# PSUM bank layout and hand-off semaphores of the DLRM tower: shared transpose/lookup banks, two-bank id spread, per-bank signals for the id transposes and the MLP

A Trainium2 kernel in raw Bass, reviewed for correctness before it was run.

## The reference

~~~python
import numpy as np
import jax
import jax.numpy as jnp
def _softmax(x, axis=-1):
    return jax.nn.softmax(x, axis=axis)
def _gelu(x):
    return jax.nn.gelu(x, approximate=True)
def _silu(x):
    return jax.nn.silu(x)
def _sigmoid(x):
    return jax.nn.sigmoid(x)
def _layernorm(x, axis=-1, eps=1e-05):
    m = jnp.mean(x, axis=axis, keepdims=True)
    v = jnp.var(x, axis=axis, keepdims=True)
    return (x - m) / jnp.sqrt(v + eps)
def _scatter_add(tgt, idx, src, axis=0):
    return tgt.at[idx].add(src)
def _segment_sum(src, seg, n):
    return jax.ops.segment_sum(src, seg, n)
kernel_name = 'mk_dlrm_tower_d1_rec_r8_31a26a'
def setup_inputs(seed: int=0):
    np.random.seed(seed)
    _w = jnp.asarray
    def _rec_inputs():
        import jax
        import jax.numpy as jnp
        _tk = jax.random.key(seed)
        ids = jnp.stack([jax.random.randint(jax.random.fold_in(_tk, 200 + f), (2048,), 0, v, jnp.int32) for f, v in enumerate([12500, 12500, 1000, 1250, 12500, 12500, 1000, 1000, 1250, 12500, 1000, 125000, 12500, 12500, 1250, 12500, 1000, 12500, 1250, 1000, 1000, 1000, 1000, 1000, 1000, 1000])], axis=1)
        tbl_0 = 0.05 * jax.random.normal(jax.random.fold_in(_tk, 500 + 0), (12500, 128), jnp.float32)
        tbl_1 = 0.05 * jax.random.normal(jax.random.fold_in(_tk, 500 + 1), (12500, 128), jnp.float32)
        tbl_2 = 0.05 * jax.random.normal(jax.random.fold_in(_tk, 500 + 2), (1000, 128), jnp.float32)
        tbl_3 = 0.05 * jax.random.normal(jax.random.fold_in(_tk, 500 + 3), (1250, 128), jnp.float32)
        tbl_4 = 0.05 * jax.random.normal(jax.random.fold_in(_tk, 500 + 4), (12500, 128), jnp.float32)
        tbl_5 = 0.05 * jax.random.normal(jax.random.fold_in(_tk, 500 + 5), (12500, 128), jnp.float32)
        tbl_6 = 0.05 * jax.random.normal(jax.random.fold_in(_tk, 500 + 6), (1000, 128), jnp.float32)
        tbl_7 = 0.05 * jax.random.normal(jax.random.fold_in(_tk, 500 + 7), (1000, 128), jnp.float32)
        tbl_8 = 0.05 * jax.random.normal(jax.random.fold_in(_tk, 500 + 8), (1250, 128), jnp.float32)
        tbl_9 = 0.05 * jax.random.normal(jax.random.fold_in(_tk, 500 + 9), (12500, 128), jnp.float32)
        tbl_10 = 0.05 * jax.random.normal(jax.random.fold_in(_tk, 500 + 10), (1000, 128), jnp.float32)
        tbl_11 = 0.05 * jax.random.normal(jax.random.fold_in(_tk, 500 + 11), (125000, 128), jnp.float32)
        tbl_12 = 0.05 * jax.random.normal(jax.random.fold_in(_tk, 500 + 12), (12500, 128), jnp.float32)
        tbl_13 = 0.05 * jax.random.normal(jax.random.fold_in(_tk, 500 + 13), (12500, 128), jnp.float32)
        tbl_14 = 0.05 * jax.random.normal(jax.random.fold_in(_tk, 500 + 14), (1250, 128), jnp.float32)
        tbl_15 = 0.05 * jax.random.normal(jax.random.fold_in(_tk, 500 + 15), (12500, 128), jnp.float32)
        tbl_16 = 0.05 * jax.random.normal(jax.random.fold_in(_tk, 500 + 16), (1000, 128), jnp.float32)
        tbl_17 = 0.05 * jax.random.normal(jax.random.fold_in(_tk, 500 + 17), (12500, 128), jnp.float32)
        tbl_18 = 0.05 * jax.random.normal(jax.random.fold_in(_tk, 500 + 18), (1250, 128), jnp.float32)
        tbl_19 = 0.05 * jax.random.normal(jax.random.fold_in(_tk, 500 + 19), (1000, 128), jnp.float32)
        tbl_20 = 0.05 * jax.random.normal(jax.random.fold_in(_tk, 500 + 20), (1000, 128), jnp.float32)
        tbl_21 = 0.05 * jax.random.normal(jax.random.fold_in(_tk, 500 + 21), (1000, 128), jnp.float32)
        tbl_22 = 0.05 * jax.random.normal(jax.random.fold_in(_tk, 500 + 22), (1000, 128), jnp.float32)
        tbl_23 = 0.05 * jax.random.normal(jax.random.fold_in(_tk, 500 + 23), (1000, 128), jnp.float32)
        tbl_24 = 0.05 * jax.random.normal(jax.random.fold_in(_tk, 500 + 24), (1000, 128), jnp.float32)
        tbl_25 = 0.05 * jax.random.normal(jax.random.fold_in(_tk, 500 + 25), (1000, 128), jnp.float32)
        _rk = jax.random.fold_in(_tk, 7)
        r_dense = -0.000520686 + 1.00062 * jax.random.normal(jax.random.fold_in(_rk, 101), (2048, 128), jnp.float32)
        W_top1 = 0.0456912 * jax.random.normal(jax.random.fold_in(_tk, 801), (479, 512), jnp.float32)
        W_top2 = 0.0441942 * jax.random.normal(jax.random.fold_in(_tk, 802), (512, 256), jnp.float32)
        W_top3 = 0.0625 * jax.random.normal(jax.random.fold_in(_tk, 803), (256, 1), jnp.float32)
        b_top1 = jnp.zeros((512,), jnp.float32)
        b_top2 = jnp.zeros((256,), jnp.float32)
        return (r_dense, ids, tbl_0, tbl_1, tbl_2, tbl_3, tbl_4, tbl_5, tbl_6, tbl_7, tbl_8, tbl_9, tbl_10, tbl_11, tbl_12, tbl_13, tbl_14, tbl_15, tbl_16, tbl_17, tbl_18, tbl_19, tbl_20, tbl_21, tbl_22, tbl_23, tbl_24, tbl_25, W_top1, b_top1, W_top2, b_top2, W_top3)
    r_dense, ids, tbl_0, tbl_1, tbl_2, tbl_3, tbl_4, tbl_5, tbl_6, tbl_7, tbl_8, tbl_9, tbl_10, tbl_11, tbl_12, tbl_13, tbl_14, tbl_15, tbl_16, tbl_17, tbl_18, tbl_19, tbl_20, tbl_21, tbl_22, tbl_23, tbl_24, tbl_25, W_top1, b_top1, W_top2, b_top2, W_top3 = _rec_inputs()
    def _L0_rec_setup():
        import jax, jax.numpy as jnp
        import numpy as np
        B, NUM_EMBS, D = (2048, 26, 128)
        key = jax.random.key(seed)
        k1, k2 = jax.random.split(key)
        dense = jax.random.normal(k1, (B, D), dtype=jnp.float32)
        embs = jax.random.normal(k2, (B, NUM_EMBS, D), dtype=jnp.float32)
        return {'dense': dense, 'embs': embs}
    _L0_rec_all = _L0_rec_setup()
    _L0_rec_in = {k: v for k, v in _L0_rec_all.items() if k in ()}
    del _L0_rec_all
    return {'r_dense': r_dense, 'ids': ids, 'tbl_0': tbl_0, 'tbl_1': tbl_1, 'tbl_2': tbl_2, 'tbl_3': tbl_3, 'tbl_4': tbl_4, 'tbl_5': tbl_5, 'tbl_6': tbl_6, 'tbl_7': tbl_7, 'tbl_8': tbl_8, 'tbl_9': tbl_9, 'tbl_10': tbl_10, 'tbl_11': tbl_11, 'tbl_12': tbl_12, 'tbl_13': tbl_13, 'tbl_14': tbl_14, 'tbl_15': tbl_15, 'tbl_16': tbl_16, 'tbl_17': tbl_17, 'tbl_18': tbl_18, 'tbl_19': tbl_19, 'tbl_20': tbl_20, 'tbl_21': tbl_21, 'tbl_22': tbl_22, 'tbl_23': tbl_23, 'tbl_24': tbl_24, 'tbl_25': tbl_25, 'W_top1': W_top1, 'b_top1': b_top1, 'W_top2': W_top2, 'b_top2': b_top2, 'W_top3': W_top3}
def reference(r_dense, ids, tbl_0, tbl_1, tbl_2, tbl_3, tbl_4, tbl_5, tbl_6, tbl_7, tbl_8, tbl_9, tbl_10, tbl_11, tbl_12, tbl_13, tbl_14, tbl_15, tbl_16, tbl_17, tbl_18, tbl_19, tbl_20, tbl_21, tbl_22, tbl_23, tbl_24, tbl_25, W_top1, b_top1, W_top2, b_top2, W_top3):
    import jax
    import jax.numpy as jnp
    def _L0_rec_ref(dense, embs):
        import jax, jax.numpy as jnp
        import numpy as np
        B, NUM_EMBS, D = (2048, 26, 128)
        T = jnp.concatenate([dense[:, None, :], embs], axis=1)
        N = T.shape[1]
        Z = jnp.einsum('bnd,bmd->bnm', T, T)
        iu0, iu1 = jnp.triu_indices(N, k=1)
        return Z[:, iu0, iu1]
    e = jnp.stack([tbl_0[ids[:, 0]], tbl_1[ids[:, 1]], tbl_2[ids[:, 2]], tbl_3[ids[:, 3]], tbl_4[ids[:, 4]], tbl_5[ids[:, 5]], tbl_6[ids[:, 6]], tbl_7[ids[:, 7]], tbl_8[ids[:, 8]], tbl_9[ids[:, 9]], tbl_10[ids[:, 10]], tbl_11[ids[:, 11]], tbl_12[ids[:, 12]], tbl_13[ids[:, 13]], tbl_14[ids[:, 14]], tbl_15[ids[:, 15]], tbl_16[ids[:, 16]], tbl_17[ids[:, 17]], tbl_18[ids[:, 18]], tbl_19[ids[:, 19]], tbl_20[ids[:, 20]], tbl_21[ids[:, 21]], tbl_22[ids[:, 22]], tbl_23[ids[:, 23]], tbl_24[ids[:, 24]], tbl_25[ids[:, 25]]], axis=1)
    z = _L0_rec_ref(r_dense, e)
    z = z.reshape(z.shape[0], -1)
    h = jnp.concatenate([z, r_dense], axis=1)
    h = jnp.maximum(h @ W_top1 + b_top1, 0.0)
    h = jnp.maximum(h @ W_top2 + b_top2, 0.0)
    y = h @ W_top3
    return y
_drawn_inputs = setup_inputs
def setup_inputs(seed=0):
    import zlib
    import numpy as np
    out = dict(_drawn_inputs(seed))
    spreads = {'b_top1': (0.0, 0.1), 'b_top2': (0.0, 0.1)}
    factors = {}
    for name, (base, spread) in spreads.items():
        noise = np.random.default_rng([zlib.crc32(name.encode()), seed]).standard_normal(out[name].shape)
        drawn = base * np.exp(spread * noise) if base else spread * noise
        out[name] = jnp.asarray(drawn.astype(out[name].dtype))
    for name, factor in factors.items():
        out[name] = (out[name] * factor).astype(out[name].dtype)
    return out
~~~

## The kernel before

This version failed with a data race:

~~~text
PsumBankConflict: PSUM bank conflict (core 0): Activation READ(mlp_ps) and the earlier PE WRITE(mlp_ps) both use PSUM bank 6, partitions 0-31, and nothing orders them: the earlier instruction is PE instruction #4 and engine Activation is only synchronized with PE instructions through #2. Two engines may not access one 2048-byte PSUM bank within the same 32-partition quadrant at the same time, reads included and whether or not their bytes overlap (here partitions 0-127 on PE and 0-7 on Activation): the bank is one single-ported RAM per partition and the hardware does not arbitrate. On trn2 the NEFF runs to completion and NRT reports TRAINIUM_NC_ERROR_TYPE_PSUM_COLLISION (NRT_EXEC_COMPLETED_WITH_ERR, code 1004), a colliding read can return corrupted data and a colliding Activation or DVE write is mostly dropped; measured for every pairing of a PE write, an Activation read or write and a DVE read or write in one block, clean across quadrants and across banks. Order the two with a semaphore wait, or put them on different banks. (neuron-cc's scheduler fences such pairs, in a pass concourse does not run; Tile serializes the accesses to each PSUM bank.)
Prior Instruction I-1212 :  PE Matmult out=[dt.float32@mlp_ps_set+384:[[1024, 128], [1, 128]]] in=[dt.float32@ident_set:[[128, 128], [1, 128]], dt.float32@ids_hot_set+24:[[248, 128], [1, 128]]] start_tensor_calc=True stop_tensor_calc=True is_transpose=True tile_size=(128, 128) tile_position=(0, 0)  update:S[ids_turned]++1
[cut]
~~~

~~~python
from contextlib import ExitStack
import concourse.bass as bass
from concourse import mybir
F32 = mybir.dt.float32
F32R = mybir.dt.float32r
F16 = mybir.dt.float16
I32 = mybir.dt.int32
U32 = mybir.dt.uint32
ALU = mybir.AluOpType
ACT = mybir.ActivationFunctionType
P = 128
ONEHOT = 8
RAWS = 4
MAX_ROUND = 4
LOW_BITS = 12
def plan(table_rows):
    nt = len(table_rows)
    least = min(table_rows)
    small = [f for f in range(nt) if table_rows[f] == least]
    onehot = sorted(small[-(ONEHOT - 1):] + small[:1])
    runs = []
    for n in range(nt + 1):
        if n - 1 in onehot:
            continue
        if runs and runs[-1][-1] == n - 1 and len(runs[-1]) < MAX_ROUND:
            runs[-1].append(n)
        else:
            runs.append([n])
    return onehot, runs
def pair_weight_pieces(nv, half, per_chunk):
    def triu(n, m):
        return n * nv - n * (n + 1) // 2 + m - n - 1
    pieces = []
    for m in range(nv - 1):
        pieces.append((triu(m, m + 1), min(half, nv - 1 - m), m // per_chunk, m % per_chunk * half, 1))
    for n in range(half):
        m = nv - half + n
        while m < nv:
            cnt = min(nv - m, per_chunk - m % per_chunk)
            pieces.append((triu(n, m), cnt, m // per_chunk, m % per_chunk * half + n + nv - m - 1, half - 1))
            m += cnt
    return pieces
def dlrm_tower(nc, r_dense, ids, tables, W1, b1, W2, b2, W3, out):
    B, NT = ids.shape
    D = r_dense.shape[1]
    F1, F2 = W1.shape[1], W2.shape[1]
    NV = NT + 1
    HALF = (NV - 1) // 2
    PAIRS = NV * HALF
    TILES = B // P
    UNITS = TILES // 2
    Q = 2 * P
    NJ, NI = 4, P // 4
    HI = NI // 2
    F1C, F2C = F1 // P, F2 // P
    PC = -(-PAIRS // P)
    MC = NV // PC
    KP = MC * HALF
    WIDE = NV + HALF
    onehot, rounds = plan([t.shape[0] for t in tables])
    NR = len(rounds)
    flat = [n for r in rounds for n in r]
    place = {n: i for i, n in enumerate(flat)}
    V = tables[onehot[0]].shape[0]
    CH = 8
    VP = V // CH
    assert VP * CH == V and VP <= P and V <= 2048 and D == P and UNITS % 2 == 0 and NR % 2 == 1
    assert NV % 2 == 1 and MC * PC == NV and KP <= P and HI * NV <= 512
    w1_pieces = pair_weight_pieces(NV, HALF, MC)
    SHUFFLED = 16 * NJ * PC
    WEIGHTS = 16 * (len(w1_pieces) + 5)
    dots = nc.dram_tensor("dots", (2, NJ, NI * WIDE * Q // NJ), F32, kind="Internal").ap()
    with ExitStack() as ctx:
        def sb(name, shape, dt):
            return ctx.enter_context(nc.sbuf_tensor(name, shape, dt))
        def psum(name, shape, dt):
            return ctx.enter_context(nc.psum_tensor(name, shape, dt))
        def sem(name):
            return ctx.enter_context(nc.semaphore(name))
        T = sb("T", [P, 2, Q, NV], F32)
        tab_hi = sb("tab_hi", [P, ONEHOT, CH, D], F32R)
        tab_lo = sb("tab_lo", [P, ONEHOT, CH, D], F32R)
        hot = sb("hot", [P, 2, CH, Q], F32R)
        rows = sb("rows", [P, 2, len(flat), D], F32)
        gram = sb("gram", [P, NV, Q // NJ], F32)
        pairs = sb("pairs", [P, PC, Q], F32)
        w1 = sb("w1", [P, PC + 1, F1], F32)
        w2 = sb("w2", [P, F1C, F2], F32)
        w3 = sb("w3", [P, F2C], F32)
        bias1 = sb("bias1", [P, F1C], F32)
        bias2 = sb("bias2", [P, F2C], F32)
        h1 = sb("h1", [P, F1C, Q], F32)
        h2 = sb("h2", [P, F2C, 2, P], F32)
        y = sb("y", [P, TILES], F32)
        ids_all = sb("ids_all", [P, TILES, NT], I32)
        ids_hot = sb("ids_hot", [P, ONEHOT * (TILES - 1) + P], F32)
        ids_t = sb("ids_t", [P, UNITS + 1, Q], F16)
        idx = sb("idx", [P, 4, NT], I32)
        ident = sb("ident", [P, P], F32)
        row_no = sb("row_no", [P, CH], F32)
        pick = sb("pick", [P, ONEHOT, P], F16)
        stage = T[:, 1].rearrange("p q n -> p (q n)")
        raw = [stage[:VP, i * CH * D:(i + 1) * CH * D] for i in range(RAWS)]
        top = [stage[:VP, (RAWS + i) * CH * D:(RAWS + i + 1) * CH * D] for i in range(2)]
        turn_ps = psum("turn_ps", [P, 2, 512], F32)
        hot_ps = psum("hot_ps", [P, 2, Q], F32)
        ids_ps = psum("ids_ps", [P, 2, Q], F32)
        gram_ps = psum("gram_ps", [P, 2, 512], F32)
        mlp_ps = psum("mlp_ps", [P, 2, 2, Q], F32)
        idx_landed = [sem(f"idx_landed{i}") for i in range(4)]
        dense_landed = [sem(f"dense_landed{i}") for i in range(2)]
        rows_landed = [[sem(f"rows_landed{i}_{r}") for r in range(NR)] for i in range(2)]
        ids_landed = sem("ids_landed")
        raw_landed = [sem(f"raw_landed{i}") for i in range(RAWS)]
        weights_landed = sem("weights_landed")
        dots_stored = sem("dots_stored")
        shuffled = sem("shuffled")
        stored = sem("stored")
        tiles_begun = sem("tiles_begun")
        ident_zero = sem("ident_zero")
        ident_ready = sem("ident_ready")
        pick_zero = sem("pick_zero")
        pick_ready = sem("pick_ready")
        row_no_ready = sem("row_no_ready")
        ids_hot_ready = sem("ids_hot_ready")
        ids_t_zero = sem("ids_t_zero")
        ids_turned = sem("ids_turned")
        ids_t_ready = sem("ids_t_ready")
        top_ready = sem("top_ready")
        hi_ready = sem("hi_ready")
        lo_ready = sem("lo_ready")
        ids_spread = sem("ids_spread")
        hot_ready = sem("hot_ready")
        hot_looked = sem("hot_looked")
        hot_evacuated = sem("hot_evacuated")
        turned = sem("turned")
        turn_free = sem("turn_free")
        gram_done = sem("gram_done")
        gram_free = sem("gram_free")
        l1_done = sem("l1_done")
        h1_ready = sem("h1_ready")
        l2_done = sem("l2_done")
        h2_ready = sem("h2_ready")
        l3_done = sem("l3_done")
        y_ready = sem("y_ready")
        ids_v = ids.rearrange("(p t) f -> p t f", p=P)
        dense_v = r_dense.rearrange("(p t) d -> p t d", p=P)
        T_tile = [[T[:, par].rearrange("p (j l i) n -> p l n j i", j=NJ, l=2)[:, l] for l in range(2)]
                  for par in range(2)]
        QJ = Q // NJ
        def tile_of(it, a, l):
            return 4 * it + 2 * a + l
        def ids_bank(u):
            bank = [mlp_ps[:, 0], mlp_ps[:, 1], hot_ps[:], ids_ps[:]][u // 2]
            return bank[:, u % 2]
        block = ctx.enter_context(nc.Block())
        @block.sync
        def _(sp):
            def load_idx(it, a, l):
                t, s = tile_of(it, a, l), (2 * a + l) % 4
                sp.dma_start(idx[:, s, :], ids_v[:, bass.ds(t, 1), :].rearrange("p a f -> p (a f)")
                             ).then_inc(idx_landed[s], 16)
            def load_dense(it, a, l):
                t = tile_of(it, a, l)
                sp.dma_start(rows[:, l, place[0], :], dense_v[:, bass.ds(t, 1), :].rearrange("p a d -> p (a d)")
                             ).then_inc(dense_landed[l], 16)
            def load_raw(k):
                if k >= RAWS:
                    sp.wait_ge(lo_ready, k - RAWS + 1)
                sp.dma_start(raw[k % RAWS], tables[onehot[k]].rearrange("(p c) d -> p (c d)", c=CH)
                             ).then_inc(raw_landed[k % RAWS], 16)
            def load_weights():
                for w_row, cnt, c, r, step in w1_pieces:
                    sp.dma_start(w1[r:r + step * (cnt - 1) + 1:step, c, :], W1[w_row:w_row + cnt, :]
                                 ).then_inc(weights_landed, 16)
                sp.dma_start(w1[:, PC, :], W1[PAIRS:PAIRS + D, :]).then_inc(weights_landed, 16)
                sp.dma_start(w2[:], W2.rearrange("(c p) f -> p c f", p=P)).then_inc(weights_landed, 16)
                with nc.allow_non_contiguous_dma(reason="a few hundred words"):
                    sp.dma_start(w3[:], W3.rearrange("(c p) o -> p (c o)", p=P)).then_inc(weights_landed, 16)
                    sp.dma_start(bias1[:], b1.rearrange("(c p) -> p c", p=P)).then_inc(weights_landed, 16)
                    sp.dma_start(bias2[:], b2.rearrange("(c p) -> p c", p=P)).then_inc(weights_landed, 16)
            def unit(it, a, last=False):
                if not last:
                    load_idx(it, a + 1, 0)
                for l in range(2):
                    if not last:
                        sp.wait_ge(turned, 2 * NR + NR * (tile_of(it, a, l) + 1))
                        load_dense(it, a + 1, l)
                        if l == 0:
                            load_idx(it, a + 1, 1)
                sp.wait_ge(gram_free, 2 + 4 * (2 * it + a + 1))
                rows_v = dots[a % 2].rearrange("j (m n i) -> (j m) n i", m=NI, n=WIDE)
                sp.dma_start(rows_v[:, 0:NV, :], gram[:]).then_inc(dots_stored, 16)
                sp.dma_start(rows_v[:, NV:WIDE, :], gram[:, 0:HALF]).then_inc(dots_stored, 16)
                sp.wait_ge(dots_stored, 32 * (2 * it + a + 1))
                for c in range(PC):
                    first, step = MC * c * WIDE + MC * c + 1, WIDE + 1
                    for j in range(NJ):
                        src = dots[a % 2, j, first * QJ:(first + MC * step) * QJ].rearrange("(m x) -> m x", m=MC)
                        sp.dma_start(pairs[0:KP, c, j * QJ:(j + 1) * QJ],
                                     src[:, 0:HALF * QJ].rearrange("m (k i) -> m k i", i=QJ)).then_inc(shuffled, 16)
            load_idx(0, 0, 0)
            sp.dma_start(ids_all[:], ids_v).then_inc(ids_landed, 16)
            load_raw(0)
            load_raw(1)
            load_idx(0, 0, 1)
            load_dense(0, 0, 0)
            load_dense(0, 0, 1)
            for k in range(2, ONEHOT):
                load_raw(k)
            load_weights()
            unit(0, 0)
            with sp.Fori(0, UNITS // 2 - 1) as it:
                unit(it, 1)
                unit(it, 2)
            unit(UNITS // 2 - 1, 1, last=True)
            sp.wait_ge(y_ready, UNITS)
            sp.dma_start(out.rearrange("(p t) o -> p (t o)", p=P), y[:]).then_inc(stored, 16)
            sp.wait_ge(stored, 16)
        @block.gpsimd
        def _(pool):
            nc.gpsimd.memset(ident[:], 0.0).then_inc(ident_zero, 1)
            pool.wait_ge(ident_zero, 1)
            nc.gpsimd.affine_select(out=ident[:], in_=ident[:], compare_op=ALU.not_equal, fill=1.0, base=0,
                                    pattern=[[-1, P]], channel_multiplier=1).then_inc(ident_ready, 1)
            nc.gpsimd.iota(row_no[:], pattern=[[1, CH]], base=0, channel_multiplier=CH,
                           allow_small_or_imprecise_dtypes=True).then_inc(row_no_ready, 1)
            pool.wait_ge(pick_zero, 1)
            nc.gpsimd.affine_select(out=pick[:], in_=pick[:], compare_op=ALU.not_equal, fill=1.0, base=0,
                                    pattern=[[-1, ONEHOT], [0, P]], channel_multiplier=1).then_inc(pick_ready, 1)
            def gather(it, a, l):
                t, s = tile_of(it, a, l), (2 * a + l) % 4
                pool.wait_ge(idx_landed[s], 16 * (it + (2 * a + l) // 4 + 1))
                pool.wait_ge(turned, NR * (t + 1))
                pool.sem_inc(tiles_begun, 1)
                for r in range(NR):
                    for n in rounds[r]:
                        if n == 0:
                            continue
                        pool.indirect_dma_start(
                            rows[:, l, place[n], :], None, tables[n - 1],
                            bass.IndirectOffsetOnAxis(ap=idx[:, s, n - 1:n].bitcast(U32), axis=0),
                        ).then_inc(rows_landed[l][r], 16)
            with pool.Fori(0, UNITS // 2) as it:
                for a in range(2):
                    for l in range(2):
                        gather(it, a, l)
        @block.vector
        def _(dve):
            nc.vector.memset(pick[:], 0.0).then_inc(pick_zero, 1)
            for h in range(2):
                nc.vector.memset(gram_ps[:, h, :], 0.0).then_inc(gram_free, 1)
            nc.vector.memset(ids_t[:], 0.0).then_inc(ids_t_zero, 1)
            nc.vector.memset(ids_hot[:, ONEHOT * TILES:], 0.0).then_inc(ids_hot_ready, 1)
            dve.wait_ge(ids_landed, 16)
            ids_hot_v = ids_hot[:, 0:ONEHOT * TILES].rearrange("p (t k) -> p t k", k=ONEHOT)
            nc.vector.tensor_copy(ids_hot_v[:, :, 0:1], ids_all[:, :, onehot[0]:onehot[0] + 1]).then_inc(ids_hot_ready, 1)
            nc.vector.tensor_copy(ids_hot_v[:, :, 1:], ids_all[:, :, onehot[1]:onehot[-1] + 1]).then_inc(ids_hot_ready, 1)
            def split(k):
                dve.wait_ge(raw_landed[k % RAWS], 16 * (k // RAWS + 1))
                if k >= 2:
                    dve.wait_ge(hi_ready, k - 1)
                nc.vector.tensor_scalar(top[k % 2].bitcast(I32), raw[k % RAWS].bitcast(I32), -(1 << LOW_BITS), None,
                                        ALU.bitwise_and).then_inc(top_ready, 1)
                dve.wait_ge(top_ready, k + 1)
                nc.vector.tensor_tensor(tab_lo[:VP, k].rearrange("p c d -> p (c d)"), raw[k % RAWS], top[k % 2],
                                        ALU.subtract).then_inc(lo_ready, 1)
            def compare(g, k):
                dve.wait_ge(ids_spread, g + 1)
                if not (isinstance(g, int) and g < 2):
                    dve.wait_ge(hot_looked, g - 1)
                nc.vector.tensor_tensor(
                    hot[:VP, k % 2], ids_ps[:VP, k % 2].unsqueeze(1).to_broadcast([VP, CH, Q]),
                    row_no[:VP, :].unsqueeze(2).to_broadcast([VP, CH, Q]), ALU.is_equal).then_inc(hot_ready, 1)
            def gram_out(it, a, l):
                for h in range(2):
                    x = 2 * tile_of(it, a, l) + h
                    dve.wait_ge(gram_done, x + 1)
                    i0 = l * NI + h * HI
                    nc.vector.tensor_copy(
                        gram[:, :, i0:i0 + HI],
                        gram_ps[:, h, 0:HI * NV].rearrange("p (i n) -> p n i", n=NV)).then_inc(gram_free, 1)
            def unit(it, a, last=False):
                g = ONEHOT * (2 * it + a + 1)
                gram_out(it, a, 0)
                if not last:
                    for k in range(2, ONEHOT // 2 + 2):
                        compare(g + k, k)
                gram_out(it, a, 1)
                if not last:
                    for k in range(ONEHOT // 2 + 2, ONEHOT):
                        compare(g + k, k)
            def next_compares(it, a):
                for k in range(2):
                    compare(ONEHOT * (2 * it + a + 1) + k, k)
            dve.wait_ge(row_no_ready, 1)
            split(0)
            compare(0, 0)
            for k in range(1, ONEHOT):
                split(k)
                compare(k, k)
            next_compares(0, 0)
            unit(0, 0)
            with dve.Fori(0, UNITS // 2 - 1) as it:
                next_compares(it, 1)
                unit(it, 1)
                next_compares(it, 2)
                unit(it, 2)
            unit(UNITS // 2 - 1, 1, last=True)
        @block.scalar
        def _(act):
            nc.scalar.nop().then_inc(turn_free, 2)
            act.wait_ge(ids_t_zero, 1)
            ids_t_v = ids_t[:].rearrange("p u (j l i) -> p u l j i", j=NJ, l=2)
            for u in range(UNITS):
                act.wait_ge(ids_turned, u + 1)
                nc.scalar.copy(ids_t_v[0:ONEHOT, u], ids_bank(u)[0:ONEHOT].rearrange("p (l j i) -> p l j i", l=2, j=NJ)
                               ).then_inc(ids_t_ready, 1)
            def hi_out(k):
                act.wait_ge(top_ready, k + 1)
                nc.scalar.copy(tab_hi[:VP, k].rearrange("p c d -> p (c d)"), top[k % 2]).then_inc(hi_ready, 1)
            def hot_out(it, a, k):
                act.wait_ge(hot_looked, ONEHOT * (2 * it + a) + k + 1)
                nc.scalar.copy(T[:, a % 2, :, onehot[k] + 1], hot_ps[:, k % 2]).then_inc(hot_evacuated, 1)
            def turn_out(it, a, l):
                for r in range(NR):
                    n, cnt = rounds[r][0], len(rounds[r])
                    act.wait_ge(turned, 2 * NR + NR * tile_of(it, a, l) + r + 1)
                    nc.scalar.copy(T_tile[a % 2][l][:, n:n + cnt],
                                   turn_ps[:, (l + r) % 2, 0:cnt * P].rearrange("p (n j i) -> p n j i", n=cnt, j=NJ)
                                   ).then_inc(turn_free, 1)
            def h1_out(it, a):
                for f in range(F1C):
                    act.wait_ge(l1_done, F1C * (2 * it + a) + f + 1)
                    nc.scalar.activation(h1[:, f], mlp_ps[:, f // 2, f % 2], ACT.Relu, bias=bias1[:, f:f + 1]
                                         ).then_inc(h1_ready, 1)
            def h2_out(it, a):
                for f in range(F2C):
                    act.wait_ge(l2_done, F2C * (2 * it + a) + f + 1)
                    nc.scalar.activation(h2[:, f].rearrange("p l (j i) -> p j l i", j=NJ),
                                         mlp_ps[:, 0, f].rearrange("p (j l i) -> p j l i", j=NJ, l=2),
                                         ACT.Relu, bias=bias2[:, f:f + 1]
                                         ).then_inc(h2_ready, 1)
            def y_out(it, a):
                act.wait_ge(l3_done, 2 * it + a + 1)
                nc.scalar.copy(y[:, bass.ds(tile_of(it, a, 0), 2)], mlp_ps[:, 1, 0, 0:2]).then_inc(y_ready, 1)
            def unit(it, a, first=False, last=False):
                turn_out(it, a, 0)
                if not first:
                    h1_out(it, a - 1)
                    h2_out(it, a - 1)
                if not last:
                    for k in range(ONEHOT // 2):
                        hot_out(it, a + 1, k)
                if not first:
                    y_out(it, a - 1)
                turn_out(it, a, 1)
                if not last:
                    for k in range(ONEHOT // 2, ONEHOT):
                        hot_out(it, a + 1, k)
            for k in range(ONEHOT):
                hi_out(k)
                if k >= 1:
                    hot_out(0, 0, k - 1)
            hot_out(0, 0, ONEHOT - 1)
            act.wait_ge(weights_landed, WEIGHTS)
            unit(0, 0, first=True)
            with act.Fori(0, UNITS // 2 - 1) as it:
                unit(it, 1)
                unit(it, 2)
            end = UNITS // 2 - 1
            unit(end, 1, last=True)
            h1_out(end, 1)
            h2_out(end, 1)
            y_out(end, 1)
        @block.tensor
        def _(pe):
            nc.tensor.nop().then_inc(turned, 2 * NR)
            def spread(it, a, k):
                pe.matmul(ids_ps[:, k % 2], pick[:, k], ids_t[:, unit_no(it, a)], start=True, stop=True
                          ).then_inc(ids_spread, 1)
            def unit_no(it, a):
                return 2 * it + a
            def lookup(it, a, k, prologue=False, final=False):
                g = ONEHOT * (2 * it + a) + k
                pe.wait_ge(hot_ready, g + 1)
                if k + 2 < ONEHOT:
                    spread(it, a, k + 2)
                elif not final:
                    spread_next(it, a, k + 2 - ONEHOT)
                if prologue:
                    pe.wait_ge(hi_ready, k + 1)
                    pe.wait_ge(lo_ready, k + 1)
                if not (prologue and k < 2):
                    pe.wait_ge(hot_evacuated, g - 1)
                for c in range(CH):
                    for half, w in enumerate((tab_hi, tab_lo)):
                        mm = pe.matmul(hot_ps[:, k % 2], w[:VP, k, c], hot[:VP, k % 2, c],
                                       start=(c == 0 and half == 0), stop=(c == CH - 1 and half == 1))
                mm.then_inc(hot_looked, 1)
            def spread_next(it, a, k):
                spread(it, a + 1, k)
            def turn(it, a, l):
                t = tile_of(it, a, l)
                use = 2 * it + a + 1
                pe.wait_ge(dense_landed[l], 16 * use)
                for r in range(NR):
                    pe.wait_ge(rows_landed[l][r], 16 * (len(rounds[r]) - (0 in rounds[r])) * use)
                    pe.wait_ge(turn_free, NR * t + r + 1)
                    for i, n in enumerate(rounds[r]):
                        mm = pe.transpose(turn_ps[:, (l + r) % 2, i * P:(i + 1) * P], rows[:, l, place[n], :], ident[:])
                    mm.then_inc(turned, 1)
            def products(it, a, l):
                t = tile_of(it, a, l)
                pe.wait_ge(turn_free, 2 + NR * (t + 1))
                if l == 0:
                    pe.wait_ge(hot_evacuated, ONEHOT * (2 * it + a + 1))
                for h in range(2):
                    pe.wait_ge(gram_free, 2 * t + h + 1)
                    for i in range(HI):
                        for j in range(NJ):
                            q = (j * 2 + l) * NI + h * HI + i
                            mm = pe.matmul(gram_ps[32 * j:32 * j + NV, h, i * NV:(i + 1) * NV],
                                           T[:, a % 2, q, :], T[:, a % 2, q, 0:NV], start=True, stop=True)
                    mm.then_inc(gram_done, 1)
            def layer1(it, a):
                pe.wait_ge(shuffled, SHUFFLED * (2 * it + a + 1))
                for f in range(F1C):
                    for c in range(PC + 1):
                        kk = P if c == PC else KP
                        rhs = T[:, a % 2, :, 0] if c == PC else pairs[:kk, c]
                        mm = pe.matmul(mlp_ps[:, f // 2, f % 2], w1[:kk, c, f * P:(f + 1) * P], rhs,
                                       start=(c == 0), stop=(c == PC))
                    mm.then_inc(l1_done, 1)
            def layer2(it, a):
                for f in range(F2C):
                    for c in range(F1C):
                        if f == 0:
                            pe.wait_ge(h1_ready, F1C * (2 * it + a) + (c + 1 if c >= 2 else 2))
                        mm = pe.matmul(mlp_ps[:, 0, f], w2[:, c, f * P:(f + 1) * P], h1[:, c],
                                       start=(c == 0), stop=(c == F1C - 1))
                    mm.then_inc(l2_done, 1)
            def layer3(it, a):
                pe.wait_ge(h2_ready, F2C * (2 * it + a + 1))
                for l in range(2):
                    for c in range(F2C):
                        mm = pe.matmul(mlp_ps[:, 1, 0, l:l + 1], h2[:, c, l], w3[:, c:c + 1],
                                       start=(c == 0), stop=(c == F2C - 1))
                mm.then_inc(l3_done, 1)
            def unit(it, a, first=False, last=False, last_lookups=False):
                turn(it, a, 0)
                if not first:
                    layer1(it, a - 1)
                products(it, a, 0)
                if not first:
                    layer2(it, a - 1)
                if not last:
                    for k in range(ONEHOT // 2):
                        lookup(it, a + 1, k)
                if not first:
                    layer3(it, a - 1)
                turn(it, a, 1)
                products(it, a, 1)
                if not last:
                    for k in range(ONEHOT // 2, ONEHOT):
                        lookup(it, a + 1, k)
            pe.wait_ge(ident_ready, 1)
            pe.wait_ge(ids_hot_ready, 3)
            for t in range(TILES):
                mm = pe.transpose(ids_bank(t // 2)[:, (t % 2) * P:(t % 2 + 1) * P],
                                  ids_hot[:, t * ONEHOT:t * ONEHOT + P], ident[:])
                if t % 2:
                    mm.then_inc(ids_turned, 1)
            pe.wait_ge(pick_ready, 1)
            pe.wait_ge(ids_t_ready, UNITS)
            spread(0, 0, 0)
            spread(0, 0, 1)
            for k in range(ONEHOT):
                lookup(0, 0, k, prologue=True)
            pe.wait_ge(weights_landed, WEIGHTS)
            unit(0, 0, first=True)
            with pe.Fori(0, UNITS // 2 - 1) as it:
                unit(it, 1)
                unit(it, 2)
            end = UNITS // 2 - 1
            unit(end, 1, last=True)
            layer1(end, 1)
            layer2(end, 1)
            layer3(end, 1)
_INS = ['r_dense', 'ids'] + [f'tbl_{i}' for i in range(26)] + ['W_top1', 'b_top1', 'W_top2', 'b_top2', 'W_top3']
def kernel(**inputs):
    import numpy as _np
    import concourse.bacc as _bacc
    from concourse import mybir as _mybir
    from concourse.bass_utils import run_bass_kernel_spmd as _run
    nc = _bacc.Bacc("TRN2", target_bir_lowering=False, num_devices=1)
    arrays, args = {}, []
    for name in _INS:
        a = _np.ascontiguousarray(inputs[name])
        arrays[f"in_{name}_dram"] = a
        args.append(nc.dram_tensor(f"in_{name}_dram", a.shape, _mybir.dt.from_np(a.dtype), kind="ExternalInput").ap())
    out = nc.dram_tensor("out_0_dram", (inputs['r_dense'].shape[0], 1), _mybir.dt.float32, kind="ExternalOutput").ap()
    dlrm_tower(nc, args[0], args[1], args[2:28], *args[28:33], out)
    r = _run(nc, [arrays], core_ids=[0])
    return r.results[0]["out_0_dram"]
~~~

## The change

The change gives each engine hand-off in PSUM a whole bank, so that PE never writes a bank that ScalarE or VectorE is reading. The embedding transposes and the one-hot lookups now take turns on the two banks of `look_ps`, numbered by `use_of`/`bank_of` and guarded by a single counter, `look_free`. The bank this frees lets `ids_ps` use two full banks. The id transposes, layer 1 and layer 2 signal only once every half of a bank has been written.

~~~diff
--- before.py
+++ after.py
@@ -101,11 +101,10 @@
         pick = sb("pick", [P, ONEHOT, P], F16)
         stage = T[:, 1].rearrange("p q n -> p (q n)")
         raw = [stage[:VP, i * CH * D:(i + 1) * CH * D] for i in range(RAWS)]
         top = [stage[:VP, (RAWS + i) * CH * D:(RAWS + i + 1) * CH * D] for i in range(2)]
-        turn_ps = psum("turn_ps", [P, 2, 512], F32)
-        hot_ps = psum("hot_ps", [P, 2, Q], F32)
-        ids_ps = psum("ids_ps", [P, 2, Q], F32)
+        look_ps = psum("look_ps", [P, 2, 512], F32)
+        ids_ps = psum("ids_ps", [P, 2, 512], F32)
         gram_ps = psum("gram_ps", [P, 2, 512], F32)
         mlp_ps = psum("mlp_ps", [P, 2, 2, Q], F32)
         idx_landed = [sem(f"idx_landed{i}") for i in range(4)]
         dense_landed = [sem(f"dense_landed{i}") for i in range(2)]
@@ -131,11 +130,10 @@
         lo_ready = sem("lo_ready")
         ids_spread = sem("ids_spread")
         hot_ready = sem("hot_ready")
         hot_looked = sem("hot_looked")
-        hot_evacuated = sem("hot_evacuated")
         turned = sem("turned")
-        turn_free = sem("turn_free")
+        look_free = sem("look_free")
         gram_done = sem("gram_done")
         gram_free = sem("gram_free")
         l1_done = sem("l1_done")
         h1_ready = sem("h1_ready")
@@ -150,10 +148,17 @@
         QJ = Q // NJ
         def tile_of(it, a, l):
             return 4 * it + 2 * a + l
         def ids_bank(u):
-            bank = [mlp_ps[:, 0], mlp_ps[:, 1], hot_ps[:], ids_ps[:]][u // 2]
-            return bank[:, u % 2]
+            banks = [mlp_ps[:, 0].rearrange("p f q -> p (f q)"), mlp_ps[:, 1].rearrange("p f q -> p (f q)"),
+                     look_ps[:, 0], look_ps[:, 1]]
+            return banks[u // 2][:, u % 2 * Q:(u % 2 + 1) * Q]
+        PER_TILE = NR + ONEHOT // 2
+        def use_of(it, a, l, i):
+            return ONEHOT + 2 * PER_TILE * (2 * it + a) + PER_TILE * l + i
+        def bank_of(l, i):
+            return (PER_TILE * l + i) % 2
+        assert ONEHOT % 2 == 0
         block = ctx.enter_context(nc.Block())
         @block.sync
         def _(sp):
             def load_idx(it, a, l):
@@ -269,9 +274,9 @@
                 dve.wait_ge(ids_spread, g + 1)
                 if not (isinstance(g, int) and g < 2):
                     dve.wait_ge(hot_looked, g - 1)
                 nc.vector.tensor_tensor(
-                    hot[:VP, k % 2], ids_ps[:VP, k % 2].unsqueeze(1).to_broadcast([VP, CH, Q]),
+                    hot[:VP, k % 2], ids_ps[:VP, k % 2, 0:Q].unsqueeze(1).to_broadcast([VP, CH, Q]),
                     row_no[:VP, :].unsqueeze(2).to_broadcast([VP, CH, Q]), ALU.is_equal).then_inc(hot_ready, 1)
             def gram_out(it, a, l):
                 for h in range(2):
                     x = 2 * tile_of(it, a, l) + h
@@ -308,36 +313,36 @@
                 unit(it, 2)
             unit(UNITS // 2 - 1, 1, last=True)
         @block.scalar
         def _(act):
-            nc.scalar.nop().then_inc(turn_free, 2)
+            nc.scalar.nop().then_inc(look_free, 2)
             act.wait_ge(ids_t_zero, 1)
             ids_t_v = ids_t[:].rearrange("p u (j l i) -> p u l j i", j=NJ, l=2)
             for u in range(UNITS):
-                act.wait_ge(ids_turned, u + 1)
+                act.wait_ge(ids_turned, u // 2 + 1)
                 nc.scalar.copy(ids_t_v[0:ONEHOT, u], ids_bank(u)[0:ONEHOT].rearrange("p (l j i) -> p l j i", l=2, j=NJ)
                                ).then_inc(ids_t_ready, 1)
             def hi_out(k):
                 act.wait_ge(top_ready, k + 1)
                 nc.scalar.copy(tab_hi[:VP, k].rearrange("p c d -> p (c d)"), top[k % 2]).then_inc(hi_ready, 1)
-            def hot_out(it, a, k):
+            def hot_out(it, a, k, bank):
                 act.wait_ge(hot_looked, ONEHOT * (2 * it + a) + k + 1)
-                nc.scalar.copy(T[:, a % 2, :, onehot[k] + 1], hot_ps[:, k % 2]).then_inc(hot_evacuated, 1)
+                nc.scalar.copy(T[:, a % 2, :, onehot[k] + 1], look_ps[:, bank, 0:Q]).then_inc(look_free, 1)
             def turn_out(it, a, l):
                 for r in range(NR):
                     n, cnt = rounds[r][0], len(rounds[r])
                     act.wait_ge(turned, 2 * NR + NR * tile_of(it, a, l) + r + 1)
                     nc.scalar.copy(T_tile[a % 2][l][:, n:n + cnt],
-                                   turn_ps[:, (l + r) % 2, 0:cnt * P].rearrange("p (n j i) -> p n j i", n=cnt, j=NJ)
-                                   ).then_inc(turn_free, 1)
+                                   look_ps[:, bank_of(l, r), 0:cnt * P].rearrange("p (n j i) -> p n j i", n=cnt, j=NJ)
+                                   ).then_inc(look_free, 1)
             def h1_out(it, a):
                 for f in range(F1C):
-                    act.wait_ge(l1_done, F1C * (2 * it + a) + f + 1)
+                    act.wait_ge(l1_done, F1C // 2 * (2 * it + a) + f // 2 + 1)
                     nc.scalar.activation(h1[:, f], mlp_ps[:, f // 2, f % 2], ACT.Relu, bias=bias1[:, f:f + 1]
                                          ).then_inc(h1_ready, 1)
             def h2_out(it, a):
+                act.wait_ge(l2_done, 2 * it + a + 1)
                 for f in range(F2C):
-                    act.wait_ge(l2_done, F2C * (2 * it + a) + f + 1)
                     nc.scalar.activation(h2[:, f].rearrange("p l (j i) -> p j l i", j=NJ),
                                          mlp_ps[:, 0, f].rearrange("p (j l i) -> p j l i", j=NJ, l=2),
                                          ACT.Relu, bias=bias2[:, f:f + 1]
                                          ).then_inc(h2_ready, 1)
@@ -350,20 +355,20 @@
                     h1_out(it, a - 1)
                     h2_out(it, a - 1)
                 if not last:
                     for k in range(ONEHOT // 2):
-                        hot_out(it, a + 1, k)
+                        hot_out(it, a + 1, k, bank_of(0, NR + k))
                 if not first:
                     y_out(it, a - 1)
                 turn_out(it, a, 1)
                 if not last:
                     for k in range(ONEHOT // 2, ONEHOT):
-                        hot_out(it, a + 1, k)
+                        hot_out(it, a + 1, k, bank_of(1, NR + k - ONEHOT // 2))
             for k in range(ONEHOT):
                 hi_out(k)
                 if k >= 1:
-                    hot_out(0, 0, k - 1)
-            hot_out(0, 0, ONEHOT - 1)
+                    hot_out(0, 0, k - 1, (k - 1) % 2)
+            hot_out(0, 0, ONEHOT - 1, (ONEHOT - 1) % 2)
             act.wait_ge(weights_landed, WEIGHTS)
             unit(0, 0, first=True)
             with act.Fori(0, UNITS // 2 - 1) as it:
                 unit(it, 1)
@@ -376,46 +381,40 @@
         @block.tensor
         def _(pe):
             nc.tensor.nop().then_inc(turned, 2 * NR)
             def spread(it, a, k):
-                pe.matmul(ids_ps[:, k % 2], pick[:, k], ids_t[:, unit_no(it, a)], start=True, stop=True
+                pe.matmul(ids_ps[:, k % 2, 0:Q], pick[:, k], ids_t[:, unit_no(it, a)], start=True, stop=True
                           ).then_inc(ids_spread, 1)
             def unit_no(it, a):
                 return 2 * it + a
-            def lookup(it, a, k, prologue=False, final=False):
+            def lookup(it, a, k, use, bank, prologue=False):
                 g = ONEHOT * (2 * it + a) + k
                 pe.wait_ge(hot_ready, g + 1)
                 if k + 2 < ONEHOT:
                     spread(it, a, k + 2)
-                elif not final:
-                    spread_next(it, a, k + 2 - ONEHOT)
+                else:
+                    spread(it, a + 1, k + 2 - ONEHOT)
                 if prologue:
                     pe.wait_ge(hi_ready, k + 1)
                     pe.wait_ge(lo_ready, k + 1)
-                if not (prologue and k < 2):
-                    pe.wait_ge(hot_evacuated, g - 1)
+                pe.wait_ge(look_free, use + 1)
                 for c in range(CH):
                     for half, w in enumerate((tab_hi, tab_lo)):
-                        mm = pe.matmul(hot_ps[:, k % 2], w[:VP, k, c], hot[:VP, k % 2, c],
+                        mm = pe.matmul(look_ps[:, bank, 0:Q], w[:VP, k, c], hot[:VP, k % 2, c],
                                        start=(c == 0 and half == 0), stop=(c == CH - 1 and half == 1))
                 mm.then_inc(hot_looked, 1)
-            def spread_next(it, a, k):
-                spread(it, a + 1, k)
             def turn(it, a, l):
-                t = tile_of(it, a, l)
                 use = 2 * it + a + 1
                 pe.wait_ge(dense_landed[l], 16 * use)
                 for r in range(NR):
                     pe.wait_ge(rows_landed[l][r], 16 * (len(rounds[r]) - (0 in rounds[r])) * use)
-                    pe.wait_ge(turn_free, NR * t + r + 1)
+                    pe.wait_ge(look_free, use_of(it, a, l, r) + 1)
                     for i, n in enumerate(rounds[r]):
-                        mm = pe.transpose(turn_ps[:, (l + r) % 2, i * P:(i + 1) * P], rows[:, l, place[n], :], ident[:])
+                        mm = pe.transpose(look_ps[:, bank_of(l, r), i * P:(i + 1) * P], rows[:, l, place[n], :], ident[:])
                     mm.then_inc(turned, 1)
             def products(it, a, l):
                 t = tile_of(it, a, l)
-                pe.wait_ge(turn_free, 2 + NR * (t + 1))
-                if l == 0:
-                    pe.wait_ge(hot_evacuated, ONEHOT * (2 * it + a + 1))
+                pe.wait_ge(look_free, 2 + use_of(it, a, l, NR))
                 for h in range(2):
                     pe.wait_ge(gram_free, 2 * t + h + 1)
                     for i in range(HI):
                         for j in range(NJ):
@@ -430,54 +429,56 @@
                         kk = P if c == PC else KP
                         rhs = T[:, a % 2, :, 0] if c == PC else pairs[:kk, c]
                         mm = pe.matmul(mlp_ps[:, f // 2, f % 2], w1[:kk, c, f * P:(f + 1) * P], rhs,
                                        start=(c == 0), stop=(c == PC))
-                    mm.then_inc(l1_done, 1)
+                    if f % 2:
+                        mm.then_inc(l1_done, 1)
             def layer2(it, a):
                 for f in range(F2C):
                     for c in range(F1C):
                         if f == 0:
                             pe.wait_ge(h1_ready, F1C * (2 * it + a) + (c + 1 if c >= 2 else 2))
                         mm = pe.matmul(mlp_ps[:, 0, f], w2[:, c, f * P:(f + 1) * P], h1[:, c],
                                        start=(c == 0), stop=(c == F1C - 1))
-                    mm.then_inc(l2_done, 1)
+                mm.then_inc(l2_done, 1)
             def layer3(it, a):
                 pe.wait_ge(h2_ready, F2C * (2 * it + a + 1))
                 for l in range(2):
                     for c in range(F2C):
                         mm = pe.matmul(mlp_ps[:, 1, 0, l:l + 1], h2[:, c, l], w3[:, c:c + 1],
                                        start=(c == 0), stop=(c == F2C - 1))
                 mm.then_inc(l3_done, 1)
-            def unit(it, a, first=False, last=False, last_lookups=False):
+            def unit(it, a, first=False, last=False):
                 turn(it, a, 0)
                 if not first:
                     layer1(it, a - 1)
                 products(it, a, 0)
                 if not first:
                     layer2(it, a - 1)
                 if not last:
                     for k in range(ONEHOT // 2):
-                        lookup(it, a + 1, k)
+                        lookup(it, a + 1, k, use_of(it, a, 0, NR + k), bank_of(0, NR + k))
                 if not first:
                     layer3(it, a - 1)
                 turn(it, a, 1)
                 products(it, a, 1)
                 if not last:
                     for k in range(ONEHOT // 2, ONEHOT):
-                        lookup(it, a + 1, k)
+                        i = NR + k - ONEHOT // 2
+                        lookup(it, a + 1, k, use_of(it, a, 1, i), bank_of(1, i))
             pe.wait_ge(ident_ready, 1)
             pe.wait_ge(ids_hot_ready, 3)
             for t in range(TILES):
                 mm = pe.transpose(ids_bank(t // 2)[:, (t % 2) * P:(t % 2 + 1) * P],
                                   ids_hot[:, t * ONEHOT:t * ONEHOT + P], ident[:])
-                if t % 2:
+                if t % 4 == 3:
                     mm.then_inc(ids_turned, 1)
             pe.wait_ge(pick_ready, 1)
             pe.wait_ge(ids_t_ready, UNITS)
             spread(0, 0, 0)
             spread(0, 0, 1)
             for k in range(ONEHOT):
-                lookup(0, 0, k, prologue=True)
+                lookup(0, 0, k, k, k % 2, prologue=True)
             pe.wait_ge(weights_landed, WEIGHTS)
             unit(0, 0, first=True)
             with pe.Fori(0, UNITS // 2 - 1) as it:
                 unit(it, 1)
~~~

## The check

The check is the build for the chip, then a run in the instruction-level simulator with its race detector on. The run must end, and the outputs must be finite and agree with the reference within bounds. The ways it can end:

A. it passes
B. a data race: two accesses to the same memory (SBUF, PSUM or DRAM) that nothing orders, a PSUM bank conflict among them
C. a semaphore race: a wait that different increments can meet, or an increment or clear that is not ordered with a wait and can change what the wait sees
D. deadlock or hang: instructions wait on each other for ever, whether the build finds the cycle, the simulator stops, or the run times out
E. NaN or inf turns up in an output or on the way
F. wrong values: finite, but they differ from the reference by more than the check allows
G. a read of memory that was never written or still holds another tile's data, or an access out of bounds
H. the build refuses the kernel: no space, an operand or instruction that the hardware rules do not allow, or a check of the builder such as low-precision accumulation
I. the chip stops the program with an error

## The review, before the run

Constants: TILES 16, UNITS 8, Q 256, NR 5 (`[0,1,2]` and four runs of four), ONEHOT 8, so PER_TILE is 9. PSUM holds four tensors of two banks each, exactly eight banks.

**look_ps (PE writes, ScalarE reads).** PE order is 8 prologue lookups (uses 0–7). Each unit then runs 5 transposes, 4 lookups, 5 transposes and 4 lookups. `use_of` = 8 + 18·unit + 9·l + i numbers these consecutively. 8 and 18 are even, so `bank_of` is use % 2. ScalarE evacuates in the same order with the same bank arguments. `look_free` starts at 2, so `pe.wait_ge(look_free, use + 1)` means uses up to use−2 are evacuated. PE writes one bank while ScalarE reads at most the other. Reads wait on `turned` or `hot_looked`, set by the last PE instruction of that use.

**products.** `2 + use_of(it, a, l, NR)` for unit 0, l=0 is 15 = 2 + 8 lookups + 5 transposes, exactly reachable. It also covers the previous unit's lookups, replacing the removed `hot_evacuated` wait.

**Id transposes.** Tiles 4b..4b+3 fill one bank, and `if t % 4 == 3` increments once. ScalarE waits `u // 2 + 1`, so it reads a bank only after all four transposes. PE waits `ids_t_ready` 8 before it reuses any of these banks. Halves and the `(l j i)` order match `tile_of`.

**ids_ps.** Lookup g waits `hot_ready` g+1 before spreading g+2 into bank k%2. VectorE may then be in compare g+1, on the other bank. The last spreads address unit 8, and `ids_t` has nine zero-filled rows.

**mlp_ps.**
- `l1_done` rises twice a unit. ScalarE waits 2·unit + f//2 + 1, so it reads bank 0 while PE fills bank 1.
- Layer 2 first waits `h1_ready` 4·unit + 2, so both bank 0 reads are over.
- `l2_done` rises once, after both halves, and matches `2 * it + a + 1`.
- Layer 3 writes bank 1 after all of h1 and h2 are ready.
- Groups sharing a bank run one after another, so clearing written-bits harms no open sum.

**Least trusted place.** `y_out` reads mlp bank 1, and the next unit's layer 1 writes it at f=2 with no direct wait on `y_ready`. ScalarE runs `y_out` before `turn_out(it, a, 1)`. PE's `products(it, a, 1)` waits for the last of those evacuations, and the next layer 1 follows. ScalarE is in-order, so this closes, including the final unit.

**Deadlock.** ScalarE's `turn_out(0)`, h1, h2, four `hot_out`, y, `turn_out(1)` follow PE's order. Turn 1's first use needs lookup k=2 evacuated, which precedes `y_out`. VectorE's compares 2–5 need at most lookup 3, and compares 6–7 need lookups 4–5. In the prologue, `split(k)` needs `hi_out(k-2)`, never a later VectorE step.

**SBUF and DRAM reuse.**
- T parity: lookups for unit u+1 follow layer 1 of u−1 on PE.
- The staging in `T[:, 1]` is closed by `hi_ready` 8 and `lo_ready` 8 before the first unit 1 lookup.
- `gram`, `dots` and `pairs` are ordered through `shuffled`, `gram_done` and `gram_free`; each unit adds 192 to `shuffled`.
- `rows`: the gather waits `turned` ≥ 5(t+1), with `turned` starting at 10, so tile t−2 is finished.
- `idx` slots are reloaded only after that tile's `turned`.

**gram_ps.** Two banks, and the `2 * t + h + 1` wait leaves VectorE on the other bank. The memset covers partitions 27–31 of each quadrant.

**Values.** The wrap-around weight pieces cover 27·13 = 351 pairs once. The column order q is the same in T, pairs, h1 and the looked-up ids. Ids below 1000 are exact in fp16. The high/low table split keeps lookups close to fp32. All 27 T columns and every row PE reads are written.

**Build.** Shapes are unchanged except plain slices. SBUF needs about 195 KB per partition. The earlier version already reached the simulator. The residual risk is that it stopped at the id transposes, so the main loop has no recorded run.

Chances: A 0.85, B 0.06, C 0.01, D 0.02, E 0.01, F 0.03, G 0.01, H 0.01, I 0.00
Forecast: A

## The result

The version deadlocked.

~~~text
DeadlockException: Deadlock detected!
simulate(): machine quiescent with 25 timeline(s) still parked — deadlock:
  core 0 I-1158: parked on SemWait { wait: SyncWait { sync_type: semaphore, id: 141, ant_name: Some("turned"), wait_mode: sem_ge_imm, wait_value: Some(86), wait_reg: None }, receive_overhead_ns: 8 }
  core 0 I-1160: parked on DeviceAcquire { device: Engine { engine: Activation, component: WAIT_STAGE }, role: OTHER, parts: DeviceParts { mask: 65535, mode: 0 } }
  core 0 I-1162: parked on DeviceAcquire { device: Engine { engine: Activation, component: WAIT_STAGE }, role: OTHER, parts: DeviceParts { mask: 65535, mode: 0 } }
  core 0 I-1164: parked on DeviceAcquire { device: Engine { engine: Activation, component: WAIT_STAGE }, role: OTHER, parts: DeviceParts { mask: 65535, mode: 0 } }
  core 0 I-1166: parked on DeviceAcquire { device: Engine { engine: Activation, component: WAIT_STAGE }, role: OTHER, parts: DeviceParts { mask: 65535, mode: 0 } }
  core 0 I-1168: parked on DeviceAcquire { device: Engine { engine: Activation, component: WAIT_STAGE }, role: OTHER, parts: DeviceParts { mask: 65535, mode: 0 } }
  core 0 I-1170: parked on DeviceAcquire { device: Engine { engine: Activation, component: WAIT_STAGE }, role: OTHER, parts: DeviceParts { mask: 65535, mode: 0 } }
  core 0 I-1172: parked on DeviceAcquire { device: Engine { engine: Activation, component: WAIT_STAGE }, role: OTHER, parts: DeviceParts { mask: 65535, mode: 0 } }
  core 0 I-1174: parked on DeviceAcquire { device: Engine { engine: Activation, component: WAIT_STAGE }, role: OTHER, parts: DeviceParts { mask: 65535, mode: 0 } }
  core 0 I-269: parked on SemWait { wait: SyncWait { sync_type: semaphore, id: 144, ant_name: Some("gram_free"), wait_mode: sem_ge_imm, wait_value: Some(34), wait_reg: None }, receive_overhead_ns: 0 }
  core 0 I-3279: parked on DeviceAcquire { device: Engine { engine: PE, component: WAIT_STAGE }, role: OTHER, parts: DeviceParts { mask: 65535, mode: 0 } }
  core 0 I-3279: parked on SemWait { wait: SyncWait { sync_type: semaphore, id: 142, ant_name: Some("look_free"), wait_mode: sem_ge_imm, wait_value: Some(144), wait_reg: None }, receive_overhead_ns: 29 }
  core 0 I-3280: parked on DeviceAcquire { device: Engine { engine: PE, component: WAIT_STAGE }, role: OTHER, parts: DeviceParts { mask: 65535, mode: 0 } }
  core 0 I-3281: parked on DeviceAcquire { device: Engine { engine: PE, component: WAIT_STAGE }, role: OTHER, parts: DeviceParts { mask: 65535, mode: 0 } }
  core 0 I-
~~~

## The repair

A later version passed the same check. Against the failing version:

~~~diff
--- before.py
+++ after.py
@@ -153,11 +153,11 @@
                      look_ps[:, 0], look_ps[:, 1]]
             return banks[u // 2][:, u % 2 * Q:(u % 2 + 1) * Q]
         PER_TILE = NR + ONEHOT // 2
-        def use_of(it, a, l, i):
-            return ONEHOT + 2 * PER_TILE * (2 * it + a) + PER_TILE * l + i
+        def use_of(it, a, l, i, last=False):
+            return ONEHOT + 2 * PER_TILE * (2 * it + a) + (NR if last else PER_TILE) * l + i
         def bank_of(l, i):
             return (PER_TILE * l + i) % 2
-        assert ONEHOT % 2 == 0
+        assert ONEHOT % 2 == 0 and (PER_TILE - NR) % 2 == 0
         block = ctx.enter_context(nc.Block())
         @block.sync
         def _(sp):
@@ -402,18 +402,18 @@
                         mm = pe.matmul(look_ps[:, bank, 0:Q], w[:VP, k, c], hot[:VP, k % 2, c],
                                        start=(c == 0 and half == 0), stop=(c == CH - 1 and half == 1))
                 mm.then_inc(hot_looked, 1)
-            def turn(it, a, l):
+            def turn(it, a, l, last=False):
                 use = 2 * it + a + 1
                 pe.wait_ge(dense_landed[l], 16 * use)
                 for r in range(NR):
                     pe.wait_ge(rows_landed[l][r], 16 * (len(rounds[r]) - (0 in rounds[r])) * use)
-                    pe.wait_ge(look_free, use_of(it, a, l, r) + 1)
+                    pe.wait_ge(look_free, use_of(it, a, l, r, last) + 1)
                     for i, n in enumerate(rounds[r]):
                         mm = pe.transpose(look_ps[:, bank_of(l, r), i * P:(i + 1) * P], rows[:, l, place[n], :], ident[:])
                     mm.then_inc(turned, 1)
-            def products(it, a, l):
+            def products(it, a, l, last=False):
                 t = tile_of(it, a, l)
-                pe.wait_ge(look_free, 2 + use_of(it, a, l, NR))
+                pe.wait_ge(look_free, 2 + use_of(it, a, l, NR, last))
                 for h in range(2):
                     pe.wait_ge(gram_free, 2 * t + h + 1)
                     for i in range(HI):
@@ -448,10 +448,10 @@
                                        start=(c == 0), stop=(c == F2C - 1))
                 mm.then_inc(l3_done, 1)
             def unit(it, a, first=False, last=False):
-                turn(it, a, 0)
+                turn(it, a, 0, last)
                 if not first:
                     layer1(it, a - 1)
-                products(it, a, 0)
+                products(it, a, 0, last)
                 if not first:
                     layer2(it, a - 1)
                 if not last:
@@ -459,8 +459,8 @@
                         lookup(it, a + 1, k, use_of(it, a, 0, NR + k), bank_of(0, NR + k))
                 if not first:
                     layer3(it, a - 1)
-                turn(it, a, 1)
-                products(it, a, 1)
+                turn(it, a, 1, last)
+                products(it, a, 1, last)
                 if not last:
                     for k in range(ONEHOT // 2, ONEHOT):
                         i = NR + k - ONEHOT // 2
~~~

## Which parts matter

Each of these was run through the same check:

- only the part of the repair at lines 156 to 160 (from `def use_of(it, a, l, i):`) of the failing version: deadlocked, as before
- only the part of the repair at lines 405 to 405 (from `def turn(it, a, l):`) of the failing version: deadlocked, as before
- the repair without its part at lines 410 to 410 (from `pe.wait_ge(look_free, use_of(it, a, l, r) + 1)`) of the failing version: deadlocked, as before
- the repair without its part at lines 451 to 454 (from `turn(it, a, 0)`) of the failing version: passed the check
- the repair without its part at lines 462 to 463 (from `turn(it, a, 1)`) of the failing version: deadlocked, as before

## Why

**The fault.** One counter, `look_free`, now counts transposes and lookups together. `use_of` numbers the uses as if every unit had both: `return ONEHOT + 2 * PER_TILE * (2 * it + a) + PER_TILE * l + i`. The term `PER_TILE * l` places 5 transposes and 4 lookups before the second tile. The last unit, `unit(end, 1, last=True)`, skips its lookups under `if not last:`, on PE and on ScalarE alike. Four uses numbered before that unit's second tile therefore never happen, and neither do their four increments.

**The numbers.** With `end` = 3, the last unit is number 7. Before it, `look_free` receives 2 from the nop, 8 from the prologue lookups and 7 · 18 = 126 from units 0 to 6, which makes 136.

- In `turn(3, 1, 0)` PE waits for 135 to 139, and in `products(3, 1, 0)` for 2 + 134 + 5 = 141. ScalarE's five evacuations bring the counter to exactly 141, so these pass.
- In `turn(3, 1, 1)`, round 0, PE waits for `use_of(...) + 1` = 8 + 126 + 9 + 0 + 1 = 144. This is the printed `look_free` wait.

**The cycle.** In PE's code the `look_free` wait of that round stands before its transposes and their `mm.then_inc(turned, 1)`. In ScalarE's code, `turn_out(3, 1, 1)` first waits for `turned` ≥ 10 + 75 + 0 + 1 = 86, the printed value, and only then copies and increments `look_free`. PE waits for three more increments of `look_free`. The only remaining ones come from ScalarE copies that wait for PE's transposes.

SP's parked wait follows from this. It needs `gram_free` ≥ 2 + 4 · 8 = 34. The last tile's products never run, so only 2 + 2 · 15 = 32 can arrive.

**The repair.** With `last`, `use_of` uses `NR` in place of `PER_TILE` for the `l` term. Round r of the last turn then waits for 140 + r. Round 0 needs 140 and has 141; each later round needs only evacuations of the round two before it or earlier. The final `products` waits for 2 + 139 + 5 = 146, which is the total.

This is a cure. Each wait in `turn` again means that every use up to the one before the previous is evacuated. Leaving out four uses keeps the bank alternation, because 4 is even, so `bank_of` can stay. The added assertion records that condition and changes nothing at these sizes.

**What the runs decide.**

- The `use_of` part alone, or the `turn` signature alone, still deadlocks: nothing passes `last` through.
- Without its change to the line 410 wait the repair deadlocks, and likewise without its change to lines 462 to 463, the calls for the second tile.
- Without its change to lines 451 to 454 it passes. For `l` = 0 the changed term is multiplied by zero, so those calls are only for uniformity.

**What the evidence does not settle.** The `products` edit was not tested on its own. By arithmetic, the old formula would make the last `products` wait for 2 + 134 + 9 + 5 = 150 against a total of 146, so it should also block (not run). The printed message is cut off, so the state of VectorE is not visible.

## On a chip

The program would hang on a chip too, since by the code the copies that could raise `look_free` from 141 to 144 all wait for PE's blocked transposes, whatever the timing. The Trainium skill's page on debugging hangs lists an unsatisfiable set of semaphore waits as a cause of kernel-level hangs; no chip run is shown.

## The review in hindsight

The step that went wrong is: "Each unit then runs 5 transposes, 4 lookups, 5 transposes and 4 lookups. `use_of` = 8 + 18·unit + 9·l + i numbers these consecutively." It assumed that all eight units have the same shape. The `unit` functions of PE and ScalarE both guard the lookups or their evacuations with `if not last:`, and the last `unit` call on each engine passes `last=True`, so the numbering has a gap of four inside the last unit.

The worked example used unit 0, where 15 is "exactly reachable". The same sum for unit 7, second tile, would have set 150 against a total of 146, and the first `look_free` wait of that tile's `turn` sets 144 against a supply of 136 + 5 = 141.

The deadlock paragraph repeated the assumption: "Turn 1's first use needs lookup k=2 evacuated". In the last unit there is no such lookup. The review did consider the final unit for `y_out`, but there it relied on `products(it, a, 1)` being reached, which the `look_free` count prevents. Its closing caution that the main loop had no recorded run was fair, but it did not lead to a count of the peeled last unit.

## What to carry to other kernels

When two counters are merged into one sequence number, recount every unit that skips part of the sequence: the first, the last and any peeled trip. For each wait in such a unit and after it, compare the threshold with the sum of the increments that can arrive without that wait having passed. A correct count for a steady trip says nothing about a trip guarded by `if not last:`. If the skipped uses also choose a bank by parity, check that the number skipped is even.
